# A change to a kernel

A Trainium2 kernel in raw Bass. Each change is traced through the code before it is run; then its result is given, and at the end why.

## The inputs

From the reference program:

~~~python
kernel_name = 'mk_xattn_ffn_d1_seqx_r8_e0f634'
~~~

The reference program's inputs, by name, type and shape:

~~~text
x: float32 [128, 64, 128]
ctx_1024: float32 [128, 64, 128]
mask_BxS2_bf0: bool [128, 64]
L0_xattn_Wq: float32 [128, 1024]
L0_xattn_Wk: float32 [128, 1024]
L0_xattn_Wv: float32 [128, 1024]
L0_xattn_Wo: float32 [1024, 128]
L0_xattn_bo: float32 [128]
L0_ffn_w_gate: float32 [512, 128]
L0_ffn_w_up: float32 [512, 128]
L0_ffn_w_down: float32 [128, 512]
~~~

## The kernel

This version passes the check below. Parts that the changes do not touch are left out, as marked.

~~~python
import math
from contextlib import ExitStack
import numpy as np
import concourse.bass as bass
from concourse import mybir
F32 = mybir.dt.float32
F32R = mybir.dt.float32r
BF16 = mybir.dt.bfloat16
U8 = mybir.dt.uint8
ALU = mybir.AluOpType
ACT = mybir.ActivationFunctionType
AX = mybir.AxisListType.X
AXY = mybir.AxisListType.XY
P = 128
FLT_MAX = float(np.finfo(np.float32).max)
ROUND = 1.5 * 2.0**23
EPS_LN = 1e-5
EPS_Q = 1e-5
QMAX = 127.0
def build(nc, v_mem, x, x_t, ctx_t, mask, wq, wk, wv, wo, bo, ffn_w, ident, causal, out):
    GROUPS, D, GP = x.shape[0], x.shape[3], x.shape[2]
    HP = wq.shape[1]
    H = 2 * HP
    DH = 64
    F = ffn_w.shape[2]
    FB = F // P
    TILES = GROUPS * GP
    QB, S = 4, 64
    R = P // QB
    QUADS = TILES // 2
    LAST = QUADS - 1
    BANK = 512
    SCALE = DH ** -0.5
    assert D == P and 2 * S == P and 2 * R == S and H == 16 and GP == 4 and GROUPS % 2 == 0 and F == BANK
    with ExitStack() as es:
        sb = lambda name, shape, dt=F32: es.enter_context(nc.sbuf_tensor(name, shape, dt))
        sem = lambda name: es.enter_context(nc.semaphore(name))
        ps = lambda name, n: es.enter_context(nc.psum_tensor(name, [P, n * BANK], F32))
# ... lines 39 to 44 left out
        ps_u = ps("ps_u", 1)
        banks = [ps_up[:, 0:BANK], ps_up[:, BANK:], ps_low[:, :], ps_kv[:, :],
                 ps_a[:, :], ps_b[:, :], ps_g[:, :], ps_u[:, :]]
# ... lines 48 to 56 left out
        wg_t = sb("wg_t", [P, F], BF16)
        wu_t = sb("wu_t", [P, F], BF16)
        wd_t = sb("wd_t", [P, FB, D], BF16)
        ws = sb("ws", [P, 3])
        ws_rec = sb("ws_rec", [P, 3])
        ws_half = sb("ws_half", [P, 1])
        neg_half = sb("neg_half", [P, 2])
# ... lines 64 to 87 left out
        xn2 = sb("xn2", [P, 2, D])
        xq = sb("xq", [P, 2, D])
        xq_t = sb("xq_t", [P, 2, P], BF16)
        amax2, clip2, qs2 = (sb(n, [P, 2]) for n in ("amax2", "clip2", "qs2"))
        g_half, h_scale, o_scale, qs3 = ([sb(f"{n}{i}", [P, 2]) for i in range(2)]
                                         for n in ("g_half", "h_scale", "o_scale", "qs3"))
        gated = sb("gated", [P, 2, F])
        gated_end = sb("gated_end", [P, 2, F])
        hid_t_end = sb("hid_t_end", [P, 2, FB, P], BF16)
        hid = sb("hid", [P, 2, F])
        hid_b = sb("hid_b", [P, 2, F], BF16)
        hid_t = sb("hid_t", [P, 2, FB, P], BF16)
        amax3, clip3, rec3 = (sb(n, [P, 2]) for n in ("amax3", "clip3", "rec3"))
        end_buf = kp[0][:, :, :].rearrange("p a b -> p (a b)")
        prob_up = [prob_up[:, :, :, :], end_buf[:, 0:1024].rearrange("p (c h j) -> p c h j", c=2, j=R)]
        prob_low = [prob_low[:, :, :], end_buf[:, 1024:1536].rearrange("p (h j) -> p h j", j=R)]
        prob_t = [prob_t[:, :, :], end_buf[:, 1536:3072].rearrange("p (a i) -> p a i", i=P)]
        vp = [vp[:, :, :, :, :], end_buf[:, 3072:7168].rearrange("p (b c a e) -> p b c a e", b=QB, c=2, e=D)]
        hid = [hid[:, :, :], end_buf[:, 7168:8192].rearrange("p (c f) -> p c f", f=F)]
        gated = [[gated[:, c, :] for c in range(2)], [gated_end[:, c, :] for c in range(2)]]
        hid_t = [hid_t[:, :, :, :], hid_t_end[:, :, :, :]]
        last = lambda n: n // LAST
        scratch = kp[1][:, :, :].rearrange("p a b -> p (a b)")
        cut = lambda i, n=1024: scratch[:, i * 1024:i * 1024 + n]
        mask_u8 = cut(0, 512).bitcast(U8)
# ... lines 113 to 124 left out
        const_set, absum_done, mean_ready, mean_done, tern_step = (sem(n) for n in (
            "const_set", "absum_done", "mean_ready", "mean_done", "tern_step"))
        m_ready, m_hi_done, m_lo_done, n_ready, n_hi_done, n_lo_done = (sem(n) for n in (
            "m_ready", "m_hi_done", "m_lo_done", "n_ready", "n_hi_done", "n_lo_done"))
        nsum_ready, nsum_done = sem("nsum_ready"), sem("nsum_done")
        bias_done, unseen_step = sem("bias_done"), sem("unseen_step")
        k_ready, scores_ready = sem("k_ready"), sem("scores_ready")
        wq_sum, wq_centred = sem("wq_sum"), sem("wq_centred")
        pt_ready, attn_ready, xqt_ready, gate_ready, up_ready, ht_moved, down_ready = (sem(n) for n in (
            "pt_ready", "attn_ready", "xqt_ready", "gate_ready", "up_ready", "ht_moved", "down_ready"))
        late_ready = sem("late_ready")
        ht_ready, ht_evac = sem("ht_ready"), sem("ht_evac")
        rows_ready, rows_evac = sem("rows_ready"), sem("rows_evac")
        rows_saved = [sem(f"rows_saved{i}") for i in range(2 * QB)]
        vp_loaded, vp_end = sem("vp_loaded"), sem("vp_end")
        cthi_ready, k_evac, pt_evac, xqt_evac, exp_done, tanh_done = (sem(n) for n in (
            "cthi_ready", "k_evac", "pt_evac", "xqt_evac", "exp_done", "tanh_done"))
        hq_ready = sem("hq_ready")
        ctlo_ready, biased, max_done, sum_step, ln1_step = (sem(n) for n in (
            "ctlo_ready", "biased", "max_done", "sum_step", "ln1_step"))
        x1_done, ln2_step, xq_ready, h_step, x2_done = (sem(n) for n in (
            "x1_done", "ln2_step", "xq_ready", "h_step", "x2_done"))
        latesum_done, late_added = sem("latesum_done"), sem("late_added")
        shifted, normed, rstd1_done, rstd2_done, xres_ready, hb_ready, laterep_done = (sem(n) for n in (
            "shifted", "normed", "rstd1_done", "rstd2_done", "xres_ready", "hb_ready", "laterep_done"))
        HEAD_ORDER = [8 * half + 2 * k + par for half in range(2) for par in range(2) for k in range(4)]
        SUM_STEPS, LN1_STEPS, LN2_STEPS, H_STEPS = 4, 5, 12, 10
        V_UNITS = K_UNITS = 8
        K_BANK, N_BANK = (4, 5, 6, 7), (0, 1, 2, 3)
        GATE_BANK = {(LAST - 2, 0): (7, 0), (LAST - 2, 1): (1, 2), (LAST - 1, 0): (7, 0), (LAST - 1, 1): (1, 2),
                     (LAST, 0): (6, 5), (LAST, 1): (7, 0)}
        gate_bank = lambda n, c: GATE_BANK.get((n, c), (6, 7))
        END_BANK = (3, 6, 7, 0, 1, 2, 3, 6)
# ... lines 158 to 163 left out
        FILL = "o0 o1 o2 o3 k0 k1 o4 k2 o5 k3 o6 k4 o7 k5 k6 k7"
        FIRST_FILL = [("v", 0, u) for u in range(V_UNITS)]
        def fills(n):
            own = FIRST_FILL if n == 0 else []
            if makes_k(n):
                return own + [("kv"[c == "o"], n + (c == "o"), int(u)) for c, u in (w for w in FILL.split())]
            return own + [("v", n + 1, u) for u in range(V_UNITS) if live(n + 1)]
        def evacuated(n, i):
            kind, m, u = fills(n)[i]
            return (k_evac, H + K_UNITS * m + u + 1) if kind == "k" else (rows_evac, V_UNITS * m + u + 1)
        PERIODS = range(QUADS - 2)
        block = es.enter_context(nc.Block())
        @block.sync
        def _(sp):
# ... lines 178 to 196 left out
            def load_xt(g):
                sp.wait_ge(scores_ready, 4 * (g - 1))
                sp.dma_start(xt[g % 2][:], x_t[g]).then_inc(xt_loaded[g % 2], 16)
            def load_ctx(g):
                sp.wait_ge(latesum_done, g - 1)
                sp.wait_ge(ctlo_ready, g - 1)
                sp.dma_start(ct[g % 2][:], ctx_t[g]).then_inc(ctx_loaded[g % 2], 16)
            def store(n):
                g, cols = n // 2, slice(2 * (n % 2), 2 * (n % 2) + 2)
                sp.wait_ge(x2_done, 2 * n + 2)
                sp.dma_start(out[g][:, cols, :], x1[g % 2][:, cols, :]).then_inc(stored[g % 2], 16)
            def turn_hid(n):
                for c in range(2):
                    sp.wait_ge(hb_ready, 2 * n + c + 1)
                    if n:
                        sp.wait_ge(down_ready, n)
                    sp.dma_start_transpose(hid_t[0][:, c, :, :], hid_b[:, c, :]).then_inc(ht_moved, 16)
            def save_row(n, u):
                jh, h4 = u // QB, u % QB
                if n >= 2:
                    sp.wait_ge(vp_loaded, 16 * (n - 1))
                sp.wait_ge(rows_evac, V_UNITS * n + u + 1)
                sp.dma_start(v_mem[n % 2, h4 * R:(h4 + 1) * R, :, jh, :], v_rows[u][:, :, :].rearrange("p a e -> p (a e)")).then_inc(rows_saved[u], 16)
            def load_v(n):
                if n and n < LAST:
                    sp.wait_ge(attn_ready, n)
                for u in range(V_UNITS):
                    sp.wait_ge(rows_saved[u], 16 * (n + 1))
                sp.dma_start(vp[last(n)].rearrange("p b c a e -> p (b c a e)"),
                             v_mem[n % 2].rearrange("p b c x -> p (b c x)")).then_inc(vp_loaded, 16)
            for n in PERIODS:
                g, r = n // 2, n % 2
# ... lines 229 to 248 left out
                if live(n + 1):
                    for u in range(4, V_UNITS):
                        save_row(n + 1, u)
            turn_hid(LAST - 3)
            load_v(LAST - 1)
            for jh in range(2):
                for u in range(QB * jh, QB * jh + QB):
                    save_row(LAST, u)
            for jh in range(2):
                for u in range(QB * jh, QB * jh + QB):
                    sp.wait_ge(rows_saved[u], 16 * (LAST + 1))
                sp.dma_start(vp[1][:, :, jh, :, :].rearrange("p b a e -> p b (a e)"),
                             v_mem[LAST % 2, :, :, jh, :]).then_inc(vp_end, 16)
            store(LAST - 3)
            turn_hid(LAST - 2)
            store(LAST - 2)
            turn_hid(LAST - 1)
            store(LAST - 1)
            store(LAST)
            for i in range(2):
                sp.wait_ge(stored[i], 16 * 2 * (GROUPS // 2))
        @block.tensor
        def _(pe):
            mm = nc.tensor.matmul
            def warm_up(count):
                for _ in range(count):
                    mm(ps_u[:, :], zeros[:, 0:P], zeros, start=True, stop=True)
            def make_m(half):
                pe.wait_ge(wqk_in[half], 32)
                pe.wait_ge(wq_centred, half + 1)
                for k in range(4):
                    for par in range(2):
                        r = slice(DH * par, DH * par + DH)
                        t = mm(banks[2 * half + par][:, k * P:(k + 1) * P], w_t[0][r, 4 * half + k, :],
                               w_t[1][r, 4 * half + k, :], start=True, stop=True)
                        if k == 3:
                            t.then_inc(m_ready, 1)
            pe.wait_ge(const_set, 1)
            warm_up(3)
            make_m(0)
            warm_up(1)
            def k_unit(h, par, dst):
                hi, lo = m_hi[:, h % 2, h // 2, :], m_lo[:, h % 2, h // 2, :]
                mm(dst, hi, ct_hi[par][:], start=True, stop=False)
                mm(dst, hi, ct_lo[par][:], start=False, stop=False)
                mm(dst, lo, ct_hi[par][:], start=False, stop=True).then_inc(k_ready, 1)
            def heads_of(w, h4):
                return w[:, h4 % 2, QB * (h4 // 2):QB * (h4 // 2) + QB, :].rearrange("p a e -> p (a e)")
            def v_unit(n, u, dst):
                par, col = n // 2 % 2, (2 * (n % 2) + u // QB) * P
                cols = slice(col, col + P)
                hi, lo = heads_of(n_hi, u % QB), heads_of(n_lo, u % QB)
                mm(dst, ct_hi[par][:, cols], hi, start=True, stop=False)
                mm(dst, ct_lo[par][:, cols], hi, start=False, stop=False)
                mm(dst, ct_hi[par][:, cols], lo, start=False, stop=True).then_inc(rows_ready, 1)
            def make_n(half):
                pe.wait_ge(wvo_in, 32)
                for k in range(4):
                    for par in range(2):
                        r, a = slice(DH * par, DH * par + DH), 2 * k + half
                        t = mm(banks[N_BANK[2 * half + par]][:, k * P:(k + 1) * P], w_t[2][r, a, :], wo_sb[r, a, :],
                               start=True, stop=True)
                        if k == 3:
                            t.then_inc(n_ready, 1)
# ... lines 313 to 327 left out
            def sum_n():
                for a in range(HP):
                    t = mm(ps_a[:, 0:D], w_t[2][:, a, :], wo_sb[:, a, :], start=(a == 0), stop=(a == HP - 1))
                t.then_inc(nsum_ready, 1)
            def mean_weights():
                pe.wait_ge(absum_done, 3)
                pe.wait_ge(const_set, 4)
                mm(ps_g[:, 0:3], ones_sb, f_sum, start=True, stop=True).then_inc(mean_ready, 1)
            def fill(n, i):
# ... lines 337 to 354 left out
                else:
                    v_unit(m, u, banks[fill_bank(n, i)])
            def fill_end(n, u):
                if u >= 6:
                    pe.wait_ge(rows_evac, V_UNITS * n + u - 5)
                elif u >= 3:
                    pe.wait_ge(biased, 3 * n + 2 + u // 5)
                elif u:
                    pe.wait_ge(h_step, H_STEPS * (n - 3) + 4)
                else:
                    pe.wait_ge(*evacuated(n - 2, len(fills(n - 2)) - 1))
                v_unit(n, u, banks[END_BANK[u]])
            def scores(n):
                g, r0, par = n // 2, n % 2, n // 2 % 2
                if r0 == 0:
                    pe.wait_ge(k_evac, H * g + H // 2)
                    pe.wait_ge(xt_loaded[par], 16 * (g // 2 + 1))
                if n == 0:
                    pe.wait_ge(n_lo_done, 2)
                elif n == LAST:
                    pe.wait_ge(biased, 3 * n - 1)
                else:
                    pe.wait_ge(*evacuated(n - 1, len(fills(n - 1)) - 3))
                part = 2 - r0
                w = H // part
                for c in range(part):
                    if c:
                        pe.wait_ge(k_evac, H * g + H)
                    for half in range(2):
                        for r in range(QB):
                            rows = slice(2 * r0 * P + r * R, 2 * r0 * P + r * R + R)
                            key = (2 * r0 + half) * P + r * R
                            col = half * BANK + c * w * R
                            t = mm(ps_up[r * R:(r + 1) * R, col:col + w * R], xt[par][:, rows],
                                   kp[par][:, c * w:(c + 1) * w, key:key + R], start=True, stop=True)
                t.then_inc(scores_ready, 1)
                if n == 0:
                    pe.wait_ge(n_lo_done, 3)
                elif n == LAST:
                    pe.wait_ge(biased, 3 * n)
                elif n:
                    pe.wait_ge(*evacuated(n - 1, len(fills(n - 1)) - 2))
                for r in range(QB):
                    rows = slice((2 * r0 + 1) * P + r * R, (2 * r0 + 1) * P + r * R + R)
                    key = 2 * r0 * P + r * R
                    t = mm(ps_low[r * R:(r + 1) * R, :], xt[par][:, rows],
                           kp[par][:, :, key:key + R], start=True, stop=True)
                t.then_inc(scores_ready, 1)
            def attend(n):
                pe.wait_ge(pt_evac, 3 * n + 3)
                if n == LAST:
                    pe.wait_ge(vp_end, 32)
                else:
                    pe.wait_ge(vp_loaded, 16 * (n + 1))
                if n and n < LAST:
                    pe.wait_ge(x1_done, n)
                    pe.wait_ge(xqt_evac, n)
                dst, pt, w = out_bank(n), prob_t[last(n)], vp[last(n)]
                for a in range(HP):
                    for r in range(QB):
                        t = mm(dst[r * R:(r + 1) * R, 0:D], pt[:, a, r * R:(r + 1) * R], w[:, r, a // QB, a % QB, :],
                               start=(a == 0), stop=(a == HP - 1))
                for a in range(QB):
                    for r in range(QB):
                        t = mm(dst[r * R:(r + 1) * R, D:2 * D], pt[:, HP + a, r * R:(r + 1) * R], w[:, r, 0, a, :],
                               start=(a == 0), stop=(a == QB - 1))
                t.then_inc(attn_ready, 1)
            def turn_hid(n, c):
                pe.wait_ge(hq_ready, 2 * n + c + 1)
                for k in range(FB):
                    t = nc.tensor.transpose(banks[1 + c][:, k * P:(k + 1) * P], hid[1][:, c, k * P:(k + 1) * P], id_sb[:])
                t.then_inc(ht_ready, 1)
            def keep_clock(n, step, count):
                pe.wait_ge(h_step, H_STEPS * n + step)
                for _ in range(count):
                    mm(banks[3], xq_t[:, 0, :], wg_t[:], start=True, stop=True)
            def down(n):
                if n == LAST:
                    pe.wait_ge(ht_evac, 2)
                else:
                    pe.wait_ge(ht_moved, 32 * n + 32)
                if n == LAST - 2:
                    pe.wait_ge(x1_done, n + 2)
                    pe.wait_ge(xqt_evac, n + 2)
                elif n > LAST - 2:
                    pe.wait_ge(x2_done, 2 * n)
                for c in range(2):
                    for k in range(FB):
                        t = mm(down_bank(n)[:, c * D:(c + 1) * D], hid_t[last(n)][:, c, k, :], wd_t[:, k, :], start=(k == 0), stop=(k == FB - 1))
                t.then_inc(down_ready, 1)
            def late(n):
                if n == 0:
                    pe.wait_ge(nsum_done, 1)
                pe.wait_ge(laterep_done, n // 2 + 1)
                col = (2 + last(n)) * D
                mm(ps_b[:, col:col + D], late_rep[:, n % 2 * QB:n % 2 * QB + QB, :].rearrange("p b i -> p (b i)"), n_sum[:],
                   start=True, stop=True).then_inc(late_ready, 1)
            def transpose_xq(n):
                for c in range(2):
                    pe.wait_ge(xq_ready, 2 * n + c + 1)
                    t = nc.tensor.transpose(out_bank(n)[:, (2 + c) * D:(3 + c) * D], xq[:, c, :], id_sb[:])
                t.then_inc(xqt_ready, 1)
            def gate_up(n, c):
                g_bank, u_bank = gate_bank(n, c)
                if c == 0:
                    pe.wait_ge(xqt_evac, n + 1)
                    if n == 0:
                        pe.wait_ge(tern_step, 9)
                if n == LAST:
                    pe.wait_ge(*((pt_evac, 3 * n + 3), (h_step, H_STEPS * (n - 1) + 2))[c])
                elif n == LAST - 1 and c == 0:
                    pe.wait_ge(h_step, H_STEPS * (n - 1) + 4)
                elif n == LAST - 2:
                    pe.wait_ge(rows_evac, V_UNITS * LAST + 4 + 2 * c)
                elif c == 0 and n:
                    pe.wait_ge(h_step, H_STEPS * (n - 1) + 4)
                elif c == 1 and n < LAST - 2:
                    pe.wait_ge(h_step, H_STEPS * n + 1)
                mm(banks[g_bank], xq_t[:, c, :], wg_t[:], start=True, stop=True).then_inc(gate_ready, 1)
                if c == 1 and n < LAST - 2:
                    pe.wait_ge(h_step, H_STEPS * n + 2)
                mm(banks[u_bank], xq_t[:, c, :], wu_t[:], start=True, stop=True).then_inc(up_ready, 1)
            def prob_transposes(n, part):
                src = (prob_low if part == 2 else prob_up)[last(n)]
                flat = (src if part == 2 else src[:, part, :, :]).rearrange("p h j -> p (h j)")
                pe.wait_ge(normed, 3 * n + part + 1)
                if n == LAST:
                    pe.wait_ge(pt_evac, 3 * n - 2 + part)
                elif part == 0:
                    pe.wait_ge(late_added, n + 1 + n // (LAST - 1))
                    if live(n, 2):
                        pe.wait_ge(x2_done, 2 * (n - 2) + 2)
                elif n == LAST - 1:
                    pe.wait_ge(rows_evac, V_UNITS * LAST + 6 + part)
                elif part == 1:
                    pe.wait_ge(nsum_done, 1)
                    if n:
                        pe.wait_ge(xqt_evac, n)
                        pe.wait_ge(x1_done, n)
                else:
                    pe.wait_ge(pt_evac, 3 * n + 1)
                for k in range(4):
                    t = nc.tensor.transpose(banks[pt_bank(n, part)][:, k * P:(k + 1) * P], flat[:, k * P:(k + 1) * P], id_sb[:])
                t.then_inc(pt_ready, 1)
# ... lines 499 to 524 left out
                    prob_transposes(n, 0)
                if live(n):
                    prob_transposes(n, 1)
                if live(n, 1):
                    gate_up(n - 1, 1)
                for i in range(12, 16):
                    fill(n, i)
                if live(n):
                    prob_transposes(n, 2)
            A, B = LAST - 1, LAST
            scores(A)
            attend(A - 1)
            scores(B)
            fill_end(B, 0)
            fill_end(B, 1)
            fill_end(B, 2)
            fill_end(B, 3)
            fill_end(B, 4)
            fill_end(B, 5)
            late(A)
            late(B)
            down(A - 2)
            transpose_xq(A - 1)
            fill_end(B, 6)
            fill_end(B, 7)
            gate_up(A - 1, 0)
            gate_up(A - 1, 1)
            prob_transposes(A, 0)
            prob_transposes(A, 1)
            prob_transposes(A, 2)
            attend(A)
            prob_transposes(B, 0)
            prob_transposes(B, 1)
            prob_transposes(B, 2)
            attend(B)
            transpose_xq(A)
            gate_up(A, 0)
            gate_up(A, 1)
            down(A - 1)
            transpose_xq(B)
            gate_up(B, 0)
            gate_up(B, 1)
            keep_clock(A, 5, 4)
            keep_clock(B, 2, 6)
            keep_clock(B, 4, 5)
            keep_clock(B, 5, 3)
            down(A)
            turn_hid(B, 0)
            turn_hid(B, 1)
            down(B)
        @block.scalar
        def _(act):
            copy = lambda dst, src, **kw: nc.scalar.activation(dst, src, ACT.Copy, **kw)
            flat = lambda t: t.rearrange("p a d -> p (a d)")
            def round_ctx(g):
                act.wait_ge(ctx_loaded[g % 2], 16 * (g // 2 + 1))
                copy(ct_hi[g % 2][:], ct[g % 2][:]).then_inc(cthi_ready, 1)
            round_ctx(0)
            def take_m(k):
                act.wait_ge(m_ready, k + 1)
                copy(flat(m_hi[:, k % 2, 4 * (k // 2):4 * (k // 2) + 4, :]), banks[k], scale=SCALE).then_inc(m_hi_done, 1)
            take_m(0)
            take_m(1)
            def take_k(par, h, n, bank):
                act.wait_ge(k_ready, n)
                copy(kp[par][:, h, :].rearrange("p (c b j) -> p c b j", b=QB, j=R),
                     banks[bank].rearrange("p (c j b) -> p c b j", b=QB, j=R)).then_inc(k_evac, 1)
            def take_n(k):
                act.wait_ge(n_ready, k + 1)
                copy(flat(n_hi[:, k % 2, 4 * (k // 2):4 * (k // 2) + 4, :]), banks[N_BANK[k]]).then_inc(n_hi_done, 1)
            for n, h in enumerate(HEAD_ORDER):
                take_k(0, h, n + 1, K_BANK[n % 4])
# ... lines 597 to 604 left out
            round_ctx(1)
            def exponential(n, c):
                act.wait_ge(shifted, 2 * n + c + 1)
                t = (prob_up, prob_low)[c][last(n)]
                nc.scalar.activation(t, t, ACT.Exp).then_inc(exp_done, 1)
            def take_n_sum():
                act.wait_ge(nsum_ready, 1)
                copy(n_sum[:], ps_a[:, 0:D], scale=1.0 / (S * R)).then_inc(nsum_done, 1)
            def take_row(n, u, bank):
                act.wait_ge(rows_ready, V_UNITS * n + u + 1)
                if n:
                    act.wait_ge(rows_saved[u], 16 * n)
                copy(flat(v_rows[u][:, :, :]), banks[bank]).then_inc(rows_evac, 1)
            def take(n, i):
                i += len(FIRST_FILL) if n == 0 else 0
                if i >= len(fills(n)):
                    return
                kind, m, u = fills(n)[i]
                if kind == "k":
                    take_k((m // 2 + 1) % 2, 8 * (m % 2) + u, H + K_UNITS * m + u + 1, i % 4)
                else:
                    take_row(m, u, fill_bank(n, i))
            def round_hid(n, c):
                act.wait_ge(h_step, H_STEPS * n + 9)
                copy(hid[last(n)][:, c, :], hid[last(n)][:, c, :], scale=qs3[last(n)][:, c:c + 1], bias=ROUND).then_inc(hq_ready, 1)
            def take_xq(n):
                act.wait_ge(xqt_ready, n + 1)
                copy(xq_t[:, :, :].rearrange("p c i -> p (c i)"), out_bank(n)[:, 2 * D:4 * D],
                     bias=-ROUND).then_inc(xqt_evac, 1)
            def take_hid(c):
                act.wait_ge(ht_ready, c + 1)
                copy(flat(hid_t[1][:, c, :, :]), banks[1 + c], bias=-ROUND).then_inc(ht_evac, 1)
            def tanh(n, c):
                act.wait_ge(gate_ready, 2 * n + c + 1)
                act.wait_ge(ln2_step, LN2_STEPS * n + 11)
                nc.scalar.activation(gated[last(n)][c], banks[gate_bank(n, c)[0]], ACT.Tanh, scale=g_half[last(n)][:, c:c + 1]).then_inc(tanh_done, 1)
            def take_probs(n, part):
                act.wait_ge(pt_ready, 3 * n + part + 1)
                copy(flat(prob_t[last(n)][:, 4 * part:4 * part + 4, :]), banks[pt_bank(n, part)]).then_inc(pt_evac, 1)
            for n in PERIODS:
                if live(n, 2):
                    round_hid(n - 2, 0)
                    round_hid(n - 2, 1)
                if n == 0:
                    for i in range(-V_UNITS, -2):
                        take(0, i)
                    exponential(0, 0)
                    take(0, -2)
# ... lines 653 to 676 left out
                if live(n, 1):
                    tanh(n - 1, 1)
                take(n, 12)
                if live(n) and n % 2 == 1 and n // 2 + 2 < GROUPS:
                    round_ctx(n // 2 + 2)
                for i in range(13, 16):
                    take(n, i)
                if live(n):
                    take_probs(n, 2)
            A, B = LAST - 1, LAST
            round_hid(A - 2, 0)
            round_hid(A - 2, 1)
            exponential(A, 0)
            exponential(A, 1)
            take_row(B, 0, END_BANK[0])
            take_row(B, 1, END_BANK[1])
            take_row(B, 2, END_BANK[2])
            take_row(B, 3, END_BANK[3])
            exponential(B, 0)
            take_row(B, 4, END_BANK[4])
            exponential(B, 1)
            take_row(B, 5, END_BANK[5])
            take_xq(A - 1)
            take_row(B, 6, END_BANK[6])
            take_row(B, 7, END_BANK[7])
            tanh(A - 1, 0)
            tanh(A - 1, 1)
            take_probs(A, 0)
            take_probs(A, 1)
            take_probs(A, 2)
            round_hid(A - 1, 0)
            round_hid(A - 1, 1)
            take_probs(B, 0)
            take_probs(B, 1)
            take_probs(B, 2)
            take_xq(A)
            tanh(A, 0)
            tanh(A, 1)
            take_xq(B)
            tanh(B, 0)
            tanh(B, 1)
            round_hid(A, 0)
# ... lines 719 to 724 left out
        def _(dve):
            v = nc.vector
            v.memset(zeros, 0.0).then_inc(const_set, 1)
            v.memset(ones_sb, 1.0).then_inc(const_set, 1)
            v.memset(neg_half[:], -0.5).then_inc(const_set, 1)
            v.memset(neg_round[:], -ROUND).then_inc(const_set, 1)
            flat = lambda t: t.rearrange("p a d -> p (a d)")
            n_part = QUADS // 4
            def make_bias(k):
                quads = slice(k * n_part, (k + 1) * n_part)
                masked = mask_u8[:, k * n_part * S:(k + 1) * n_part * S].rearrange("p (n j) -> p n j", j=S)
                v.scalar_tensor_tensor(bias_up[:, quads, :], masked, -FLT_MAX,
                                       causal_sb[:, 0:S].rearrange("p (o j) -> p o j", o=1).broadcast_to([P, n_part, S]),
                                       ALU.mult, ALU.min).then_inc(bias_done, 1)
                v.scalar_tensor_tensor(bias_low[:, quads, :], masked[:, :, 0:R], -FLT_MAX,
                                       causal_sb[:, S:].rearrange("p (o j) -> p o j", o=1).broadcast_to([P, n_part, R]),
                                       ALU.mult, ALU.min).then_inc(bias_done, 1)
            def centre_wq(half):
                dve.wait_ge(wqk_in[half], 32)
                w = w_t[1][:, 4 * half:4 * half + 4, :]
                v.tensor_reduce(wq_mean[:, 4 * half:4 * half + 4], w, AX, ALU.add).then_inc(wq_sum, 1)
                dve.wait_ge(wq_sum, half + 1)
                v.scalar_tensor_tensor(w, wq_mean[:, 4 * half:4 * half + 4].rearrange("p (a o) -> p a o", o=1).broadcast_to([P, 4, D]),
                                       -1.0 / D, w, ALU.mult, ALU.add).then_inc(wq_centred, 1)
            def ln1_stats(m):
                g = m // 2
                dve.wait_ge(xres_loaded[g % 2], 16 * (g // 2 + 1))
                for c in range(2):
                    v.bn_stats(st1[:, c, :], x_res[g % 2][:, 2 * (m % 2) + c, :]).then_inc(ln1_step, 1)
                for c in range(2):
                    dve.wait_ge(ln1_step, LN1_STEPS * m + c + 1)
                    v.bn_aggr(mv1[:, c, :], st1[:, c, :]).then_inc(ln1_step, 1)
                dve.wait_ge(ln1_step, LN1_STEPS * m + 4)
                v.tensor_scalar(ve1[:], mv1[:, :, 1], EPS_LN, None, ALU.add).then_inc(ln1_step, 1)
            def sum_ctx(g):
                dve.wait_ge(ctx_loaded[g % 2], 16 * (g // 2 + 1))
                v.tensor_reduce(late_sum[g % 2][:].rearrange("p (r b) -> p r b", b=QB),
                                ct[g % 2][:].rearrange("p (r c j b) -> p r c b j", c=2, b=QB, j=R)[:, :, 1, :, :], AX,
                                ALU.add).then_inc(latesum_done, 1)
            def low_part(dst, src, hi, factor, done):
                v.scalar_tensor_tensor(flat(dst), src, factor, flat(hi).bitcast(F32),
                                       ALU.mult, ALU.subtract).then_inc(done, 1)
            def m_low(k):
                dve.wait_ge(m_hi_done, k + 1)
                half = slice(4 * (k // 2), 4 * (k // 2) + 4)
                low_part(m_lo[:, k % 2, half, :], banks[k], m_hi[:, k % 2, half, :], SCALE, m_lo_done)
            def n_low(k):
                dve.wait_ge(n_hi_done, k + 1)
                half = slice(4 * (k // 2), 4 * (k // 2) + 4)
                low_part(n_lo[:, k % 2, half, :], banks[N_BANK[k]], n_hi[:, k % 2, half, :], 1.0, n_lo_done)
# ... lines 775 to 796 left out
            def sum_weights():
                dve.wait_ge(ffn_in, 48)
                for w in range(3):
                    v.tensor_reduce(f_sum[:, w:w + 1], tern[w], AX, ALU.add, apply_absolute_value=True).then_inc(absum_done, 1)
            def make_ternary():
# ... lines 802 to 807 left out
                for w, dst in enumerate((wg_t[:, :], wu_t[:, :], flat(wd_t[:, :, :]))):
                    v.tensor_scalar(tern[w], tern[w], ws_rec[:, w:w + 1], ROUND, ALU.mult, ALU.add).then_inc(tern_step, 1)
                    dve.wait_ge(tern_step, 3 * w + 1)
                    v.tensor_scalar(tern[w], tern[w], ROUND, 1.0, ALU.subtract, ALU.min).then_inc(tern_step, 1)
                    dve.wait_ge(tern_step, 3 * w + 2)
                    v.tensor_scalar(dst, tern[w], -1.0, None, ALU.max).then_inc(tern_step, 1)
            by_head = [t.rearrange("p c h j -> p h c j") for t in prob_up]
            def shift_scores(n):
                dve.wait_ge(rstd1_done, n + 1)
                dve.wait_ge(scores_ready, 2 * n + 1)
                for c in range(2):
                    v.scalar_tensor_tensor(prob_up[last(n)][:, c, :, :], banks[c].rearrange("p (h j) -> p h j", j=R), rs1[:, 0:1],
                                           bias_up[:, n:n + 1, c * R:(c + 1) * R].broadcast_to([P, H, R]),
                                           ALU.mult, ALU.add).then_inc(biased, 1)
                dve.wait_ge(scores_ready, 2 * n + 2)
                v.scalar_tensor_tensor(prob_low[last(n)], ps_low[:, :].rearrange("p (h j) -> p h j", j=R), rs1[:, 1:2],
                                       bias_low[:, n:n + 1, :].broadcast_to([P, H, R]), ALU.mult, ALU.add).then_inc(biased, 1)
                dve.wait_ge(biased, 3 * n + 2)
                v.tensor_reduce(row_max[last(n)][:, 0, :], by_head[last(n)], AXY, ALU.max).then_inc(max_done, 1)
                dve.wait_ge(biased, 3 * n + 3)
                v.tensor_reduce(row_max[last(n)][:, 1, :], prob_low[last(n)], AX, ALU.max).then_inc(max_done, 1)
            def sum_rows(n, c):
                dve.wait_ge(exp_done, 2 * n + c + 1)
                if c == 0:
                    v.tensor_reduce(row_sum[last(n)][:, 0, :], by_head[last(n)], AXY, ALU.add).then_inc(sum_step, 1)
                else:
                    v.tensor_reduce(row_sum[last(n)][:, 1, :], prob_low[last(n)], AX, ALU.add).then_inc(sum_step, 1)
            def invert_sums(n):
                dve.wait_ge(sum_step, SUM_STEPS * n + 2)
                v.tensor_scalar(row_sum[last(n)][:, 1, :], row_sum[last(n)][:, 1, :], unseen[:, n:n + 1], None, ALU.add).then_inc(sum_step, 1)
                dve.wait_ge(sum_step, SUM_STEPS * n + 3)
                v.reciprocal(row_rec[last(n)][:, :, :], row_sum[last(n)][:, :, :]).then_inc(sum_step, 1)
            def first_residual(n):
                g, cols = n // 2, slice(2 * (n % 2), 2 * (n % 2) + 2)
                x1_n = x1[g % 2][:, cols, :]
                if g >= 2:
                    dve.wait_ge(stored[g % 2], 16 * 2 * (g // 2))
                dve.wait_ge(attn_ready, n + 1)
                dve.wait_ge(late_added, n + 1)
                v.tensor_tensor(x1_n, out_bank(n)[:, 0:2 * D].rearrange("p (c d) -> p c d", d=D), x_res[g % 2][:, cols, :],
                                ALU.add).then_inc(x1_done, 1)
                dve.wait_ge(x1_done, n + 1)
                for c in range(2):
                    v.bn_stats(st2[:, c, :], x1_n[:, c, :]).then_inc(ln2_step, 1)
                for c in range(2):
                    dve.wait_ge(ln2_step, LN2_STEPS * n + c + 1)
                    v.bn_aggr(mv2[:, c, :], st2[:, c, :]).then_inc(ln2_step, 1)
                dve.wait_ge(ln2_step, LN2_STEPS * n + 4)
                v.tensor_scalar(ve2[:], mv2[:, :, 1], EPS_LN, None, ALU.add).then_inc(ln2_step, 1)
            def quantise_x(n):
                g, f = n // 2, LN2_STEPS * n
                x1_n = x1[g % 2][:, 2 * (n % 2):2 * (n % 2) + 2, :]
                dve.wait_ge(rstd2_done, n + 1)
                for c in range(2):
                    v.tensor_scalar(xn2[:, c, :], x1_n[:, c, :], mv2[:, c, 0:1], rs2[:, c:c + 1],
                                    ALU.subtract, ALU.mult).then_inc(ln2_step, 1)
                dve.wait_ge(ln2_step, f + 7)
                v.tensor_reduce(amax2[:], xn2[:], AX, ALU.max, apply_absolute_value=True).then_inc(ln2_step, 1)
                dve.wait_ge(ln2_step, f + 8)
                v.tensor_scalar(clip2[:], amax2[:], EPS_Q, 1.0 / QMAX, ALU.max, ALU.mult).then_inc(ln2_step, 1)
                dve.wait_ge(ln2_step, f + 9)
                v.reciprocal(qs2[:], clip2[:]).then_inc(ln2_step, 1)
                v.tensor_scalar(g_half[last(n)][:], clip2[:], ws_half[:], None, ALU.mult).then_inc(ln2_step, 1)
                dve.wait_ge(ln2_step, f + 10)
                if n:
                    dve.wait_ge(xqt_ready, n)
                for c in range(2):
                    v.tensor_scalar(xq[:, c, :], xn2[:, c, :], qs2[:, c:c + 1], ROUND,
                                    ALU.mult, ALU.add).then_inc(xq_ready, 1)
                dve.wait_ge(ln2_step, f + 11)
                v.scalar_tensor_tensor(h_scale[last(n)][:], g_half[last(n)][:], ws[:, 1:2], clip2[:], ALU.mult, ALU.mult).then_inc(ln2_step, 1)
            def gate_hid(n, c):
                f = H_STEPS * n + 2 * c
                g_bank, u_bank = gate_bank(n, c)
                gat = gated[last(n)][c]
                dve.wait_ge(tanh_done, 2 * n + c + 1)
                v.scalar_tensor_tensor(gat, gat, 1.0, banks[g_bank], ALU.add, ALU.mult).then_inc(h_step, 1)
                dve.wait_ge(h_step, f + 1)
                dve.wait_ge(up_ready, 2 * n + c + 1)
                if n and n < LAST:
                    dve.wait_ge(hb_ready, 2 * (n - 1) + c + 1)
                v.tensor_tensor(hid[last(n)][:, c, :], gat, banks[u_bank], ALU.mult).then_inc(h_step, 1)
            def scale_hid(n):
                f = H_STEPS * n
                dve.wait_ge(h_step, f + 4)
                v.tensor_reduce(amax3[:], hid[last(n)], AX, ALU.max, apply_absolute_value=True).then_inc(h_step, 1)
                dve.wait_ge(h_step, f + 5)
                dve.wait_ge(ln2_step, LN2_STEPS * n + 12)
                v.tensor_tensor(clip3[:], amax3[:], h_scale[last(n)][:], ALU.mult).then_inc(h_step, 1)
                dve.wait_ge(h_step, f + 6)
                v.tensor_scalar(clip3[:], clip3[:], EPS_Q, None, ALU.max).then_inc(h_step, 1)
                dve.wait_ge(h_step, f + 7)
                v.reciprocal(rec3[:], clip3[:]).then_inc(h_step, 1)
                dve.wait_ge(h_step, f + 8)
                v.scalar_tensor_tensor(qs3[last(n)][:], rec3[:], QMAX, h_scale[last(n)][:], ALU.mult, ALU.mult).then_inc(h_step, 1)
                v.tensor_scalar(o_scale[last(n)][:], clip3[:], ws[:, 2:3], 1.0 / QMAX, ALU.mult, ALU.mult).then_inc(h_step, 1)
            def second_residual(n):
                dve.wait_ge(down_ready, n + 1)
                dve.wait_ge(h_step, H_STEPS * n + 10)
                for c in range(2):
                    o = x1[n // 2 % 2][:, 2 * (n % 2) + c, :]
                    v.scalar_tensor_tensor(o, down_bank(n)[:, c * D:(c + 1) * D], o_scale[last(n)][:, c:c + 1], o,
                                           ALU.mult, ALU.add).then_inc(x2_done, 1)
            def add_late(n):
                g = n // 2
                o = x_res[g % 2][:, 2 * (n % 2) + 1, :]
                dve.wait_ge(late_ready, n + 1)
                dve.wait_ge(xres_ready, n + 1)
                col = (2 + last(n)) * D
                v.scalar_tensor_tensor(o, ps_b[:, col:col + D], unseen[:, n:n + 1], o, ALU.mult, ALU.add).then_inc(late_added, 1)
            for n in PERIODS:
                if live(n):
# ... lines 920 to 939 left out
                    gate_hid(n - 1, 0)
                if live(n, 1):
                    gate_hid(n - 1, 1)
                    scale_hid(n - 1)
                if n == 0:
                    make_ternary()
            A, B = LAST - 1, LAST
            shift_scores(A)
            ln1_stats(B)
            first_residual(A - 1)
            shift_scores(B)
            sum_rows(A, 0)
            quantise_x(A - 1)
            sum_rows(A, 1)
            second_residual(A - 2)
            add_late(A)
            invert_sums(A)
            add_late(B)
            sum_rows(B, 0)
            sum_rows(B, 1)
            invert_sums(B)
            gate_hid(A - 1, 0)
            gate_hid(A - 1, 1)
            scale_hid(A - 1)
            first_residual(A)
            quantise_x(A)
            first_residual(B)
            quantise_x(B)
            gate_hid(A, 0)
            gate_hid(A, 1)
            second_residual(A - 1)
# ... lines 971 to 977 left out
        def _(pool):
            p = nc.gpsimd
            def rstd(dst, src, done):
                p.tensor_tensor(dst[:], src[:], neg_half[:], ALU.pow).then_inc(done, 1)
            def residual(n):
                g, cols = n // 2, slice(2 * (n % 2), 2 * (n % 2) + 2)
                pool.wait_ge(rstd1_done, n + 1)
                p.tensor_tensor(x_res[g % 2][:, cols, :], x_res[g % 2][:, cols, :],
                                bo_sb[:].rearrange("p (o d) -> p o d", o=1).broadcast_to([P, 2, D]),
                                ALU.add).then_inc(xres_ready, 1)
            def spread_late(g):
                pool.wait_ge(latesum_done, g + 1)
                if g:
                    pool.wait_ge(late_ready, 2 * g)
                p.tensor_copy(late_rep[:], late_sum[g % 2][:].rearrange("p (b o) -> p b o", o=1)
                              .broadcast_to([P, 2 * QB, R])).then_inc(laterep_done, 1)
            def rstd1(m):
                pool.wait_ge(ln1_step, LN1_STEPS * m + 5)
                rstd(rs1, ve1, rstd1_done)
            def rows(t, heads, keys):
                return t.rearrange("p (h o) -> p h o", o=1).broadcast_to([P, heads, keys])
            pool.wait_ge(const_set, 4)
            rstd1(0)
            spread_late(0)
            pool.wait_ge(bo_in, 16)
            residual(0)
            def split_ctx(g):
                pool.wait_ge(cthi_ready, g + 1)
                p.tensor_tensor(ct_lo[g % 2][:], ct[g % 2][:], ct_hi[g % 2][:].bitcast(F32), ALU.subtract).then_inc(ctlo_ready, 1)
            def lift_hid(n):
                for c in range(2):
                    pool.wait_ge(hq_ready, 2 * n + c + 1)
                    if n:
                        pool.wait_ge(ht_moved, 32 * n)
                    p.tensor_tensor(hid_b[:, c, :], hid[0][:, c, :], neg_round[:].broadcast_to([P, F]), ALU.add).then_inc(hb_ready, 1)
            def lower_upper(n):
                up, top = prob_up[last(n)], row_max[last(n)]
                pool.wait_ge(max_done, 2 * n + 1)
                p.tensor_tensor(up, up, top[:, 0, :].rearrange("p (c h o) -> p c h o", c=1, o=1)
                                .broadcast_to([P, 2, H, R]), ALU.subtract).then_inc(shifted, 1)
            def lower_lower(n):
                low, top = prob_low[last(n)], row_max[last(n)]
                pool.wait_ge(max_done, 2 * n + 2)
                p.tensor_tensor(low, low, rows(top[:, 1, :], H, R), ALU.subtract).then_inc(shifted, 1)
            def normalise(n):
                up, low, rec = prob_up[last(n)], prob_low[last(n)], row_rec[last(n)]
                pool.wait_ge(sum_step, SUM_STEPS * n + 4)
                for half in range(2):
                    p.tensor_tensor(up[:, half, :, :], up[:, half, :, :],
                                    rows(rec[:, 0, :], H, R), ALU.mult).then_inc(normed, 1)
                p.tensor_tensor(low, low, rows(rec[:, 1, :], H, R), ALU.mult).then_inc(normed, 1)
            def rstd2(n):
                pool.wait_ge(ln2_step, LN2_STEPS * n + 5)
                rstd(rs2, ve2, rstd2_done)
# ... lines 1032 to 1050 left out
            A, B = LAST - 1, LAST
# ... lines 1052 to 1065 left out
def kernel(**inputs):
# ... lines 1067 to 1070 left out
    B, S, D = x.shape
    R, QB = S // 2, 2 * P // S
# ... lines 1073 to 1092 left out
    args = [nc.dram_tensor(name, a.shape, mybir.dt.from_np(a.dtype), kind="ExternalInput").ap() for name, a in arrays.items()]
    out = nc.dram_tensor("out", arrays["in_x"].shape, F32, kind="ExternalOutput").ap()
    v_mem = nc.dram_tensor("v_mem", [2, P, QB, 2, QB * D], F32, kind="Internal").ap()
# ... lines 1096 to 1100 left out
~~~

## The check

Each version is built for the chip and then run in the instruction-level simulator with its race detector on. The run must end, and the outputs must be finite and agree with the reference within bounds. A version can fail by a data race, a semaphore race, a deadlock, NaN or inf, wrong values, a read of memory that it has not written, or a refusal by the build. The simulator fills memory that was never written with NaN and refuses most reads of bytes that still belong to an earlier tile.

## Change 1, to the kernel above

~~~diff
--- before.py
+++ after.py
@@ -97,6 +97,7 @@
         hid = sb("hid", [P, 2, F])
         hid_b = sb("hid_b", [P, 2, F], BF16)
         hid_t = sb("hid_t", [P, 2, FB, P], BF16)
+        silu_in = sb("silu_in", [P, 1])
         amax3, clip3, rec3 = (sb(n, [P, 2]) for n in ("amax3", "clip3", "rec3"))
         end_buf = kp[0][:, :, :].rearrange("p a b -> p (a b)")
         prob_up = [prob_up[:, :, :, :], end_buf[:, 0:1024].rearrange("p (c h j) -> p c h j", c=2, j=R)]
@@ -136,7 +137,7 @@
         ht_ready, ht_evac = sem("ht_ready"), sem("ht_evac")
         rows_ready, rows_evac = sem("rows_ready"), sem("rows_evac")
         rows_saved = [sem(f"rows_saved{i}") for i in range(2 * QB)]
-        vp_loaded, vp_end = sem("vp_loaded"), sem("vp_end")
+        vp_loaded = sem("vp_loaded")
         cthi_ready, k_evac, pt_evac, xqt_evac, exp_done, tanh_done = (sem(n) for n in (
             "cthi_ready", "k_evac", "pt_evac", "xqt_evac", "exp_done", "tanh_done"))
         hq_ready = sem("hq_ready")
@@ -258,7 +259,7 @@
                 for u in range(QB * jh, QB * jh + QB):
                     sp.wait_ge(rows_saved[u], 16 * (LAST + 1))
                 sp.dma_start(vp[1][:, :, jh, :, :].rearrange("p b a e -> p b (a e)"),
-                             v_mem[LAST % 2, :, :, jh, :]).then_inc(vp_end, 16)
+                             v_mem[LAST % 2, :, :, jh, :]).then_inc(vp_loaded, 16)
             store(LAST - 3)
             turn_hid(LAST - 2)
             store(LAST - 2)
@@ -402,10 +403,7 @@
                 t.then_inc(scores_ready, 1)
             def attend(n):
                 pe.wait_ge(pt_evac, 3 * n + 3)
-                if n == LAST:
-                    pe.wait_ge(vp_end, 32)
-                else:
-                    pe.wait_ge(vp_loaded, 16 * (n + 1))
+                pe.wait_ge(vp_loaded, 16 * (n + 1 + last(n)))
                 if n and n < LAST:
                     pe.wait_ge(x1_done, n)
                     pe.wait_ge(xqt_evac, n)
@@ -428,6 +426,10 @@
                 pe.wait_ge(h_step, H_STEPS * n + step)
                 for _ in range(count):
                     mm(banks[3], xq_t[:, 0, :], wg_t[:], start=True, stop=True)
+            def fill_clock(n, bank, count):
+                pe.wait_ge(rows_evac, V_UNITS * LAST + 3)
+                for _ in range(count):
+                    mm(banks[bank], xq_t[:, 0, :], wg_t[:], start=True, stop=True)
             def down(n):
                 if n == LAST:
                     pe.wait_ge(ht_evac, 2)
@@ -534,24 +536,26 @@
             A, B = LAST - 1, LAST
             scores(A)
             attend(A - 1)
-            scores(B)
             fill_end(B, 0)
             fill_end(B, 1)
             fill_end(B, 2)
+            scores(B)
             fill_end(B, 3)
             fill_end(B, 4)
             fill_end(B, 5)
+            fill_end(B, 6)
+            fill_end(B, 7)
             late(A)
             late(B)
             down(A - 2)
+            fill_clock(A, 7, 4)
+            prob_transposes(A, 0)
+            fill_clock(A, 7, 3)
             transpose_xq(A - 1)
-            fill_end(B, 6)
-            fill_end(B, 7)
+            prob_transposes(A, 1)
+            prob_transposes(A, 2)
             gate_up(A - 1, 0)
             gate_up(A - 1, 1)
-            prob_transposes(A, 0)
-            prob_transposes(A, 1)
-            prob_transposes(A, 2)
             attend(A)
             prob_transposes(B, 0)
             prob_transposes(B, 1)
@@ -568,9 +572,9 @@
             keep_clock(B, 2, 6)
             keep_clock(B, 4, 5)
             keep_clock(B, 5, 3)
-            down(A)
             turn_hid(B, 0)
             turn_hid(B, 1)
+            down(A)
             down(B)
         @block.scalar
         def _(act):
@@ -627,6 +631,9 @@
             def round_hid(n, c):
                 act.wait_ge(h_step, H_STEPS * n + 9)
                 copy(hid[last(n)][:, c, :], hid[last(n)][:, c, :], scale=qs3[last(n)][:, c:c + 1], bias=ROUND).then_inc(hq_ready, 1)
+            def load_silu():
+                act.wait_ge(const_set, 4)
+                nc.scalar.activation(silu_in[:], neg_half[:, 0:1], ACT.Silu)
             def take_xq(n):
                 act.wait_ge(xqt_ready, n + 1)
                 copy(xq_t[:, :, :].rearrange("p c i -> p (c i)"), out_bank(n)[:, 2 * D:4 * D],
@@ -637,7 +644,8 @@
             def tanh(n, c):
                 act.wait_ge(gate_ready, 2 * n + c + 1)
                 act.wait_ge(ln2_step, LN2_STEPS * n + 11)
-                nc.scalar.activation(gated[last(n)][c], banks[gate_bank(n, c)[0]], ACT.Tanh, scale=g_half[last(n)][:, c:c + 1]).then_inc(tanh_done, 1)
+                kind = ACT.Silu if n >= LAST - 2 else ACT.Tanh
+                nc.scalar.activation(gated[last(n)][c], banks[gate_bank(n, c)[0]], kind, scale=g_half[last(n)][:, c:c + 1]).then_inc(tanh_done, 1)
             def take_probs(n, part):
                 act.wait_ge(pt_ready, 3 * n + part + 1)
                 copy(flat(prob_t[last(n)][:, 4 * part:4 * part + 4, :]), banks[pt_bank(n, part)]).then_inc(pt_evac, 1)
@@ -686,24 +694,25 @@
             A, B = LAST - 1, LAST
             round_hid(A - 2, 0)
             round_hid(A - 2, 1)
-            exponential(A, 0)
-            exponential(A, 1)
             take_row(B, 0, END_BANK[0])
             take_row(B, 1, END_BANK[1])
             take_row(B, 2, END_BANK[2])
+            exponential(A, 0)
+            exponential(A, 1)
             take_row(B, 3, END_BANK[3])
+            take_row(B, 4, END_BANK[4])
+            take_row(B, 5, END_BANK[5])
             exponential(B, 0)
-            take_row(B, 4, END_BANK[4])
+            take_row(B, 6, END_BANK[6])
             exponential(B, 1)
-            take_row(B, 5, END_BANK[5])
+            take_row(B, 7, END_BANK[7])
+            load_silu()
+            take_probs(A, 0)
             take_xq(A - 1)
-            take_row(B, 6, END_BANK[6])
-            take_row(B, 7, END_BANK[7])
+            take_probs(A, 1)
+            take_probs(A, 2)
             tanh(A - 1, 0)
             tanh(A - 1, 1)
-            take_probs(A, 0)
-            take_probs(A, 1)
-            take_probs(A, 2)
             round_hid(A - 1, 0)
             round_hid(A - 1, 1)
             take_probs(B, 0)
@@ -867,7 +876,8 @@
                 v.tensor_scalar(clip2[:], amax2[:], EPS_Q, 1.0 / QMAX, ALU.max, ALU.mult).then_inc(ln2_step, 1)
                 dve.wait_ge(ln2_step, f + 9)
                 v.reciprocal(qs2[:], clip2[:]).then_inc(ln2_step, 1)
-                v.tensor_scalar(g_half[last(n)][:], clip2[:], ws_half[:], None, ALU.mult).then_inc(ln2_step, 1)
+                g_scale = ws[:, 0:1] if n >= LAST - 2 else ws_half[:]
+                v.tensor_scalar(g_half[last(n)][:], clip2[:], g_scale, None, ALU.mult).then_inc(ln2_step, 1)
                 dve.wait_ge(ln2_step, f + 10)
                 if n:
                     dve.wait_ge(xqt_ready, n)
@@ -875,18 +885,22 @@
                     v.tensor_scalar(xq[:, c, :], xn2[:, c, :], qs2[:, c:c + 1], ROUND,
                                     ALU.mult, ALU.add).then_inc(xq_ready, 1)
                 dve.wait_ge(ln2_step, f + 11)
-                v.scalar_tensor_tensor(h_scale[last(n)][:], g_half[last(n)][:], ws[:, 1:2], clip2[:], ALU.mult, ALU.mult).then_inc(ln2_step, 1)
+                if n >= LAST - 2:
+                    v.tensor_scalar(h_scale[last(n)][:], clip2[:], ws[:, 1:2], None, ALU.mult).then_inc(ln2_step, 1)
+                else:
+                    v.scalar_tensor_tensor(h_scale[last(n)][:], g_half[last(n)][:], ws[:, 1:2], clip2[:], ALU.mult, ALU.mult).then_inc(ln2_step, 1)
             def gate_hid(n, c):
                 f = H_STEPS * n + 2 * c
                 g_bank, u_bank = gate_bank(n, c)
                 gat = gated[last(n)][c]
                 dve.wait_ge(tanh_done, 2 * n + c + 1)
-                v.scalar_tensor_tensor(gat, gat, 1.0, banks[g_bank], ALU.add, ALU.mult).then_inc(h_step, 1)
-                dve.wait_ge(h_step, f + 1)
+                if n < LAST - 2:
+                    v.scalar_tensor_tensor(gat, gat, 1.0, banks[g_bank], ALU.add, ALU.mult).then_inc(h_step, 1)
+                    dve.wait_ge(h_step, f + 1)
                 dve.wait_ge(up_ready, 2 * n + c + 1)
                 if n and n < LAST:
                     dve.wait_ge(hb_ready, 2 * (n - 1) + c + 1)
-                v.tensor_tensor(hid[last(n)][:, c, :], gat, banks[u_bank], ALU.mult).then_inc(h_step, 1)
+                v.tensor_tensor(hid[last(n)][:, c, :], gat, banks[u_bank], ALU.mult).then_inc(h_step, 1 if n < LAST - 2 else 2)
             def scale_hid(n):
                 f = H_STEPS * n
                 dve.wait_ge(h_step, f + 4)
@@ -949,12 +963,12 @@
             first_residual(A - 1)
             shift_scores(B)
             sum_rows(A, 0)
-            quantise_x(A - 1)
             sum_rows(A, 1)
+            invert_sums(A)
             second_residual(A - 2)
             add_late(A)
-            invert_sums(A)
             add_late(B)
+            quantise_x(A - 1)
             sum_rows(B, 0)
             sum_rows(B, 1)
             invert_sums(B)
~~~

### Trace

1. Hunks in diff order.
- New `silu_in` tile, `[P, 1]` fp32 in SBUF.
- `vp_end` is dropped. The two final `v_mem` to `vp[1]` loads on the sync queue now increment `vp_loaded`.
- `attend` waits `vp_loaded >= 16 * (n + 1 + last(n))` for every n.
- `fill_clock` is new: matmuls from `xq_t` and `wg_t` into a given bank (7).
- PE tail: `scores(B)` moves after `fill_end(B, 2)`. `fill_end(B, 6)` and `(B, 7)` move before `late`. `prob_transposes(A, *)` moves before `gate_up(A - 1, *)`. `down(A)` moves after `turn_hid(B, *)`.
- ACT: `load_silu`; Silu replaces Tanh for n >= LAST-2; the tail order is changed to match.
- DVE: `g_half` and `h_scale` for n >= LAST-2; `gate_hid` drops one instruction there and increments `h_step` by 2; tail reorder.

2. New tile and `load_silu`. It reads `neg_half[:, 0:1]` after `act.wait_ge(const_set, 4)`, and the third memset writes those bytes. `silu_in` is never read. A tile of four bytes per partition needs no space sum.

3. Silu algebra. Is the value unchanged? Before: tanh(g·clip2·ws/2), then (t+1)·g·up, with `h_scale` = clip2·ws_half·ws[1]·clip2. That equals silu(g·clip2·ws0)·up·clip2·ws[1], taking `ws_half` as ws0/2, as its name says (the writing line is left out). After: `g_half` = clip2·`ws[:, 0:1]`, Silu gives the whole gate, and `h_scale` = clip2·`ws[:, 1:2]`. The results agree. `clip2` is covered by the wait at `f + 9`, and `ln2_step` still receives 12 increments per quad.

4. `h_step` counts. Each `gate_hid(n, c)` formerly gave 1+1 and now gives 2. `scale_hid` waits f+4, still reached after both halves. PE waits that see these quads are `H_STEPS * (LAST - 1) + 2`, `H_STEPS * (LAST - 2) + 4`, and `keep_clock` at +5, +2, +4, +5; all are met. The +1 waits are under `n < LAST - 2`, where the old path is kept. This closes.

5. `fill_clock(A, 7, ...)`. Bank 7 was last filled by `fill_end(B, 2)`, `END_BANK[2]` = 7, and `rows_evac >= 8*LAST + 3` says `take_row(B, 2)` has read it. `gate_up(A - 1, 0)` writes bank 7 later on the same queue. Can `take_xq(A - 1)` overwrite `xq_t` while it is read? It waits `xqt_ready`, incremented by `transpose_xq(A - 1)`, which follows both bursts; the Trainium skill's tensor engine page states that matmuls start and complete in program order. No race here.

6. Moved fills and scores. `fill_end(B, 0..2)` uses banks 3, 6, 7; `scores(B)` uses 0, 1, 2 and waits `biased >= 3*LAST - 1`, then `3*LAST`, both from `shift_scores(A)`. Units 3 to 5 then take banks 0, 1, 2 after `biased` reaches 3·LAST+2, +2, +3. Units 6 and 7 take banks 3 and 6 after `rows_evac` 8·LAST+1 and +2. ACT takes rows 0 to 2 before `exponential(A, *)`; no wait of those fills depends on that exponential. No cycle is visible.

7. Could the transposes and gates deadlock? `prob_transposes(A, 0)` waits `late_added >= LAST + 1`, so both `add_late` calls must run. They follow `second_residual(A - 2)` on DVE, which needs `down(A - 2)`, ahead on PE. `quantise_x(A - 1)` comes after, and `transpose_xq(A - 1)` waits on it later on PE. ACT runs `take_probs(A, 0)` before `take_xq(A - 1)`, in PE's order. The remaining Pool tail is left out, so its order is not judged.

8. `gate_up(A - 1)` now follows `prob_transposes(A, *)`. Its banks are (7, 0) and (1, 2), covered by `rows_evac` 8·LAST+4 and +6. `pt_bank` is left out, but parts 1 and 2 wait `rows_evac` +7 and +8, the evacuations of banks 3 and 6. No printed line shows an overlap.

9. `down(A)` after `turn_hid(B, *)`. If DVE waited on `down(A)` before scaling B, this would hang. However, `keep_clock(B, 5, 3)` already stood ahead of `down(A)` and needs `scale_hid(B)` to have begun. `scale_hid` is one call without a wait on `down_ready`, so `hq_ready` for B can follow. Not a deadlock from the printed lines.

10. `vp_loaded`, the merged semaphore. `load_v(0)` through `load_v(LAST - 1)` give 16 each, so LAST·16 in all. The two end loads then raise it to 16·(LAST+2). `attend(LAST)` waits 16·(LAST+2), every increment, which is sound. `attend(A)`, A = LAST-1, waits 16·LAST, meant to be load A alone.

11. Can the end loads' increments help meet that 16·LAST wait? Earlier loads are separated: `load_v(n)` waits `attn_ready >= n`, so `attend(n - 1)` has run and had itself waited `vp_loaded >= 16 * n`. For the end loads, after `load_v(LAST - 1)` SP runs `save_row(LAST, u)`. Its `vp_loaded` wait is 16·(LAST-1), proving only load LAST-2. Its `rows_evac` wait is 8·LAST+u+1, from `fill_end(B, u)` and `take_row(B, u)`, all issued on PE before `attend(A)`. Then come `rows_saved[u] >= 16 * (LAST + 1)` and the load.

12. Does any of those waits imply that load A has landed? PE's first wait for 16·LAST is in `attend(A)`, after all eight fills. ACT's rows wait on `rows_ready` and `rows_saved`. The saves of B write `v_mem[1]` while load A reads `v_mem[0]` (LAST is odd), so the data does not link them. Thus no wait on `vp_loaded` itself keeps load A and the end loads apart.

13. Queue order alone does not rescue it. The Trainium skill's DMA page says completion is not FIFO per issuing engine, and that two in-flight DMAs sharing a semaphore can let the earlier one's wait pass on the later one's partial increments. If load A and the end loads are in flight together, then from 16·(LAST-1), 16·LAST can be met by some engines of load A plus some of the end loads, with `vp[0]` partly stale. Formerly `vp_end` kept those increments away.

14. Weighing. The wait `vp_loaded >= 16 * LAST` in `attend(A)` can be met by increments of three DMAs if nothing orders the end loads after load A. If that order is missing, it is missing on every schedule, whichever load happens to land first. Stale `vp[0]` data would only be a consequence. The other places close or rest on unseen lines without a visible fault. The forecast is that the race detector reports a semaphore race on `vp_loaded`.

Verdict before the run: it fails with a semaphore race (chance of passing: 8 in 100).

### Result

The version passed the check.

## Why change 1 passed

A near version failed with a data race:

~~~text
PsumBankConflict: PSUM bank conflict (core 0): PE WRITE(ps_u) and the earlier Activation READ(ps_u) both use PSUM bank 7, partitions 0-31, and nothing orders them: the earlier instruction is Activation instruction #827 and engine PE is only synchronized with Activation instructions through #826.
Prior Instruction I-9291 : ACT Activation wait:S[rows_saved2]>=496 out=[dt.float32@v_rows2_set:[[512, 128], [1, 512]]] in=[dt.float32@ps_u_set:[[512, 128], [1, 512]], 0, 1, 0] func=ActivationFunctionType.Copy  update:S[rows_evac]++1
[cut]
~~~

From that version to this one:

~~~diff
--- before.py
+++ after.py
@@ -428,4 +428,5 @@
                     mm(banks[3], xq_t[:, 0, :], wg_t[:], start=True, stop=True)
             def fill_clock(n, bank, count):
+                pe.wait_ge(rows_evac, V_UNITS * LAST + 3)
                 for _ in range(count):
                     mm(banks[bank], xq_t[:, 0, :], wg_t[:], start=True, stop=True)
@@ -632,6 +633,6 @@
                 copy(hid[last(n)][:, c, :], hid[last(n)][:, c, :], scale=qs3[last(n)][:, c:c + 1], bias=ROUND).then_inc(hq_ready, 1)
             def load_silu():
-                act.wait_ge(const_set, 1)
-                nc.scalar.activation(silu_in[:], silu_in[:], ACT.Silu)
+                act.wait_ge(const_set, 4)
+                nc.scalar.activation(silu_in[:], neg_half[:, 0:1], ACT.Silu)
             def take_xq(n):
                 act.wait_ge(xqt_ready, n + 1)
~~~

The easiest place to break was `fill_clock(A, 7, 4)`: it writes bank 7, the bank that `fill_end(B, 2)` fills and `take_row(B, 2, END_BANK[2])` reads. What keeps it right is `pe.wait_ge(rows_evac, V_UNITS * LAST + 3)`.

The near version lacked that line. Its message names a PE write of `ps_u`, bank 7, against Activation instruction #827, a read with `wait:S[rows_saved2]>=496`. Since 496 = 16·31, this is `take_row` for unit 2 with LAST = 31. PE was ordered only through #826: `fill_end(B, 7)` waits `rows_evac` 8·31 + 2 = 250, likely row 1's evacuation. The added wait is 251, which includes row 2. The rule, that two engines on one bank and quadrant must be ordered, comes from the message and the PSUM page.

The near version also had Silu read `silu_in`, which nothing wrote. The passing one reads `neg_half[:, 0:1]` after `const_set` 4. The message does not report that read.

The merged `vp_loaded` passed the detector although no printed wait on `vp_loaded` itself separates load A from the end loads. The end loads' increments are safe if they are ordered after the wait in `attend(A)`, or after the increments that this wait counted; here SP issues the end loads only after its `rows_saved[u] >= 16 * (LAST + 1)` waits, for saves that it issued behind load A. The single issuing queue alone does not give it. The DMA page says that completion is not FIFO per issuing engine, but also that each engine's increment lands only after every earlier write from that SDMA engine; the chip was not run.

The trace in hindsight. Steps 11 to 14 led to the wrong forecast. The counts hold: `load_v(LAST - 1)` brings `vp_loaded` to 16·LAST, and `save_row(LAST, u)` waits only 16·(LAST-1). The DMA page does describe the hazard of two DMAs in flight on one semaphore.

Steps 12 to 14 looked for a wait on `vp_loaded` itself and gave the printed `rows_saved[u] >= 16 * (LAST + 1)` waits, for saves issued behind load A, no credit for ordering the end loads. All these increments come from `sp.dma_start` calls, issued in program order; the pass shows the detector did not flag them.

The printed code shows the single issuing queue and also, before the end loads, the waits on saves issued behind load A. That argued for lower confidence in a semaphore race report. Step 5 correctly closed the bank 7 hazard that the near version hit.

To carry over. When matmuls that only keep the clock busy are added to a PSUM bank, find that bank's last reader on another engine and check that the wait count includes that very read. When DMA loads from one queue are merged onto one semaphore, check whether each increment that a wait does not count is ordered after that wait or after the increments it counts; the shared queue alone does not order them.
